# A change to a kernel

A Trainium2 kernel in raw Bass. Each change is traced through the code before it is run; then its result is given, and at the end why.

## The inputs

From the reference program:

~~~python
kernel_name = 'mk_prb_d1_jaxref_r4_d640e3'
~~~

The reference program's inputs, by name, type and shape:

~~~text
L0_attn_hidden_states: float32 [16, 512, 256]
L0_attn_up_w: float32 [512, 256]
L0_attn_gate_w: float32 [512, 256]
L0_attn_conv_w: float32 [512, 4]
L0_attn_conv_b: float32 [512]
L0_attn_q_w: float32 [64, 512]
L0_attn_k_w: float32 [64, 512]
L0_attn_g_w: float32 [64, 512]
L0_attn_g_b: float32 [64]
L0_attn_tau_w: float32 [64, 512]
L0_attn_tau_b: float32 [64]
L0_attn_ig_w1: float32 [16, 512]
L0_attn_ig_w2: float32 [512, 16]
L0_attn_ig_b2: float32 [512]
L0_attn_residual_weight: float32 [512]
L0_attn_norm_weight: float32 [512]
L0_attn_down_w: float32 [256, 512]
L0_ffn_w1_w: float32 [1024, 256]
L0_ffn_w1_s: float32 [1024]
L0_ffn_w2_w: float32 [1024, 256]
L0_ffn_w2_s: float32 [1024]
L0_ffn_h1_w: float32 [1024, 1024]
L0_ffn_h1_s: float32 [1024]
L0_ffn_h2_w: float32 [1024, 1024]
L0_ffn_h2_s: float32 [1024]
L0_ffn_w3_w: float32 [256, 1024]
L0_ffn_w3_s: float32 [256]
~~~

## The kernel

This version passes the check below. Parts that the changes do not touch are left out, as marked.

~~~python
from contextlib import ExitStack
import concourse.bass as bass
import numpy as np
from concourse import mybir
F32 = mybir.dt.float32
F32R = mybir.dt.float32r
ALU = mybir.AluOpType
ACT = mybir.ActivationFunctionType
P = 128
B, T, H = 16, 512, 256
DI, K, R, W = 512, 64, 16, 4
F = 1024
CH = 128
NC = 2
N = CH * NC
HALVES = T // N
HB, DB, FB = H // P, DI // P, F // P
LEVELS = 7
UP = CH // 2
EPS = 1e-5
# ... lines 21 to 23 left out
LOG_DEG = 10
# ... lines 25 to 28 left out
def log1p_ratio():
    e = (np.cos(np.pi * (np.arange(400) + 0.5) / 400) + 1) / 2
    c = np.polynomial.Chebyshev.fit(e, np.log1p(e) / e, LOG_DEG, domain=[0, 1])
    return [float(x) for x in c.convert(kind=np.polynomial.Polynomial).coef]
class Signal:
    def __init__(self, sem, per_half, primed=0):
        self.sem, self.n, self.primed = sem, per_half, primed
    def at(self, half, k=None):
        seq, place = half
# ... lines 38 to 44 stand in the diff
            return ctx.enter_context(nc.sbuf_tensor(name, shape, dt))
        def sig(name, per_half, primed=0):
            return Signal(ctx.enter_context(nc.semaphore(name)), per_half, primed)
# ... lines 48 to 58 left out
        convb_s = sb("convb_s", [P, DB])
        projb_s = sb("projb_s", [P, 1])
        projb_half = sb("projb_half", [P, 1])
        resw_s = sb("resw_s", [P, DB])
        normw_s = sb("normw_s", [P, DB])
        s1_s, s2_s = sb("s1_s", [P, FB]), sb("s2_s", [P, FB])
        sh1_s, sh2_s = sb("sh1_s", [P, FB]), sb("sh2_s", [P, FB])
# ... lines 66 to 81 stand in the diff
        shift = sb("shift", [P, DB, N])
        parth, partl = sb("parth", [P, DB, N], F32R), sb("partl", [P, DB, N], F32R)
# ... lines 84 to 105 stand in the diff
        stage_in = [sem(f"stage_in{i}") for i in range(SLOTS)]
        prep_act, prep_dve, prep_pe, prep_pool = sem("prep_act"), sem("prep_dve"), sem("prep_pe"), sem("prep_pool")
        x_in = [sem(f"x_in{i}") for i in range(HALVES)]
        x_out = [sem(f"x_out{i}") for i in range(HALVES)]
        up_mm, z_mm, l1_mm, gate_mm = sig("up_mm", 2), sig("z_mm", 1), sig("l1_mm", FB), sig("gate_mm", 2)
        xt_mm, ig_mm, pr_mm, dg_mm = sig("xt_mm", NC), sig("ig_mm", NC), sig("pr_mm", 1), sig("dg_mm", 1)
        lv_mm, kt_mm, ot_mm, su_mm = sig("lv_mm", NC), sig("kt_mm", 1), sig("ot_mm", NC), sig("su_mm", NC)
        h1_mm, h2_mm, dn_mm = sig("h1_mm", 4), sig("h2_mm", 4), sig("dn_mm", 1)
# ... lines 114 to 142 stand in the diff
        @block.sync
        def _(sp):
            sp.sem_inc(x_out[1], 16)
            sp.dma_start(xin[:, 0, :, :], x[0]).then_inc(x_in[0], 16)
# ... lines 147 to 196 left out
        def _(pe):
            def wide(o, pairs, start=True, stop=True):
                for i, (a, b) in enumerate(pairs):
                    mm = pe.matmul(o, a, b, start=start and i == 0, stop=stop and i == len(pairs) - 1)
                return mm
# ... lines 202 to 206 left out
            def fw(name, k, lo, hi):
                return wwhole[:, WHOLE[f"{name}{k}"], lo:hi]
# ... lines 209 to 215 left out
            def ln_transpose(me, first=False):
# ... lines 217 to 219 left out
                for h in range(HB):
                    for c in range(NC):
                        mm = pe.transpose(ab[2][:, h * N + c * CH:h * N + (c + 1) * CH], xn[:, c, h * P:(h + 1) * P], ident_s[:])
                mm.then_inc(ln_mm.sem, 1)
            ln_transpose((0, -1), True)
            def half(seq, p, last):
                me, prev = (seq, p), (seq, p - 1)
                xh, xl = xnth, xntl
                pe.wait_ge(ln_hi.sem, ln_hi.at(prev))
                pe.wait_ge(ln_lo.sem, ln_lo.at(prev))
                pe.wait_ge(prep_act, ready(["up"]))
                pe.wait_ge(prep_dve, ready(["up"]))
                for b in range(2):
                    pe.wait_ge(o_d.sem, o_d.at(prev, b + 1))
                    for m in (2 * b, 2 * b + 1):
                        pairs = []
                        for k in range(HB):
                            pairs += three(*split_w("up", k, m * P, (m + 1) * P, DI), xh[:, k, :], xl[:, k, :])
                        mm = wide(ab[b][:, (m % 2) * N:(m % 2 + 1) * N], pairs)
                    mm.then_inc(up_mm.sem, 1)
                pairs = []
                for k in range(HB):
                    pairs += three(combh[:, k, :], combl[:, k, :], xh[:, k, :], xl[:, k, :])
# ... lines 243 to 249 stand in the diff
                        pe.wait_ge(l1_d.sem, l1_d.at(me, m - 3))
                    for j, w in enumerate(("w1", "w2")):
                        pairs = []
                        for k in range(HB):
                            wb = fw(w, k, m * P, (m + 1) * P)
                            pairs += [(wb, xh[:, k, :]), (wb, xl[:, k, :])]
                        mm = wide(fb[m % 4][:, j * N:(j + 1) * N], pairs)
                    mm.then_inc(l1_mm.sem, 1)
                def gate(b):
# ... lines 259 to 265 stand in the diff
                            pairs += three(*split_w("gate", k, m * P, (m + 1) * P, DI), xh[:, k, :], xl[:, k, :])
                        mm = wide(ab[2 + b][:, (m % 2) * N:(m % 2 + 1) * N], pairs)
                    mm.then_inc(gate_mm.sem, 1)
                pe.wait_ge(prep_act, ready(["w11", "w21"]))
                pe.wait_ge(prep_dve, ready(["w11", "w21"]))
                for m in range(4):
                    layer1(m)
# ... lines 273 to 278 left out
                for c in range(NC):
                    pe.wait_ge(x_ev.sem, x_ev.at(me))
                    for d in range(DB):
                        mm = pe.transpose(ab[c][:, d * P:(d + 1) * P], xbuf[:, d, W - 1 + c * CH:W - 1 + (c + 1) * CH], ident_s[:])
# ... lines 283 to 289 left out
                for j in range(2):
# ... lines 291 to 294 left out
                    mm = wide(ab[2][:, j * N:(j + 1) * N], pairs)
# ... lines 296 to 300 left out
                def hidden(name, b, ih, il, done):
                    for m in (2 * b, 2 * b + 1):
                        pairs = []
                        for k in range(FB):
                            wb = fw(name, k, m * P, (m + 1) * P)
                            pairs += [(wb, ih[:, k, :]), (wb, il[:, k, :])]
                        mm = wide(fb[b][:, (m % 2) * N:(m % 2 + 1) * N], pairs)
                    mm.then_inc(done.sem, 1)
                for b in range(4):
                    pe.wait_ge(l1_d.sem, l1_d.at(me, b + 5))
                    hidden("h1", b, hid0h, hid0l, h1_mm)
# ... lines 312 to 323 stand in the diff
                    pe.wait_ge(v_d.sem, v_d.at(me, c + 1))
# ... lines 325 to 336 stand in the diff
                    carried = not (p == 0 and c == 0)
                    if carried:
                        pe.wait_ge(st_d.sem, st_d.at(me, 1) if c else st_d.at(prev, 2))
                        pe.wait_ge(qd_d.sem, qd_d.at(me))
                    for d in range(DB):
# ... lines 342 to 371 stand in the diff
                for c in range(NC):
                    t = slice(c * CH, (c + 1) * CH)
                    pairs = []
                    for k in range(DB):
                        wh, wl = split_w("down", k, 0, H, H)
# ... lines 377 to 392 stand in the diff
                    half(seq, p, False)
            for p in range(HALVES):
                half(B - 1, p, True)
        @block.scalar
        def _(act):
            act.wait_ge(const_in, 16 * len(CONSTS))
            def ln_high(me):
# ... lines 400 to 402 left out
                act.activation(xnth[:], ab[2][:].rearrange("p (h t) -> p h t", h=HB), ACT.Copy).then_inc(ln_hi.sem, 1)
            for n, name in enumerate(CHUNKS):
# ... lines 405 to 410 left out
                if name == "down":
                    for d in range(DB):
                        mul = act.activation(whi[:, SPLIT[name], d * H:(d + 1) * H], stage_slot(n)[:, d * H:(d + 1) * H], ACT.Copy,
                                             scale=normw_s[:, d:d + 1])
# ... lines 415 to 417 left out
                else:
                    act.activation(wwhole[:, WHOLE[name], 0:STAGE // 2], stage_slot(n)[:, 0:STAGE // 2], ACT.Copy).then_inc(prep_act, 1)
            def half(seq, p, last):
                me, prev = (seq, p), (seq, p - 1)
                for b in range(2):
                    act.wait_ge(up_mm.sem, up_mm.at(me, b + 1))
                    if b == 0:
                        act.wait_ge(halo_d.sem, halo_d.at(prev))
                    act.activation(xbuf[:, 2 * b:2 * b + 2, W - 1:], ab[b][:].rearrange("p (d t) -> p d t", d=2), ACT.Copy).then_inc(x_ev.sem, 1)
                act.wait_ge(z_mm.sem, z_mm.at(me))
                act.activation(zb[0:R, :], ab[2][0:R, 0:N], ACT.Copy).then_inc(z_ev.sem, 1)
                act.wait_ge(x_ev.sem, x_ev.at(me))
                for d in range(DB):
                    act.activation(shift[:, d, :], xbuf[:, d, 0:N], ACT.Identity, bias=convb_s[:, d:d + 1],
                                   scale=convw_s[:, d, 0:1]).then_inc(tap0.sem, 1)
                def high(src, dst, b, done):
# ... lines 434 to 486 stand in the diff
                        act.wait_ge(*free)
                    for j in range(2):
                        act.activation(raw[:, b % 2, j, :], fb[b][:, j * N:(j + 1) * N], ACT.Gelu,
                                       scale=scales[:, 2 * b + j:2 * b + j + 1]).then_inc(done.sem, 1)
                    act.wait_ge(done.sem, done.at(me, 2 * b + 2))
                    high(raw[:, b % 2, :, :], dst, b, done_hi)
                for b in range(4):
                    lo = (hid0_lo, b + 3) if b < 2 else (hid1_lo, b - 1)
                    gelu(h1_mm, sh1_s, hid1h, b, gelu1_d, hid1_hi, (lo[0].sem, lo[0].at(me, lo[1])))
                act.wait_ge(kt_mm.sem, kt_mm.at(me))
                act.wait_ge(rkn_d.sem, rkn_d.at(me))
                for c in range(NC):
                    act.activation(kdt[:, c, :], ab[2][:, c * K:(c + 1) * K], ACT.Copy, scale=rkn[:, c:c + 1]).then_inc(kd_ev.sem, 1)
# ... lines 500 to 511 stand in the diff
                    half(seq, p, False)
            for p in range(HALVES):
                half(B - 1, p, True)
        @block.vector
        def _(dve):
            poly = log1p_ratio()
            for s in (o_d, fin_d, msq_d, halo_d):
                dve.sem_inc(s.sem, s.primed)
            def low(dst, src, hi):
                return dve.tensor_tensor(dst, src, hi.bitcast(F32), ALU.subtract)
# ... lines 522 to 531 left out
            def variances(me):
# ... lines 533 to 536 left out
                dve.tensor_scalar(varp[:], mv[:, :, 1], EPS, None, ALU.add).then_inc(var_d.sem, 1)
            def normalise(me):
# ... lines 539 to 541 left out
                for c in range(NC):
                    ts = dve.tensor_scalar(xn[:, c, :], xin[:, nxt, c, :], mv[:, c, 0:1], rstd[:, c:c + 1], ALU.subtract, ALU.mult)
                ts.then_inc(xn_d.sem, 1)
            def ln_low(me):
                dve.wait_ge(ln_hi.sem, ln_hi.at(me))
                low(xntl[:], ab[2][:].rearrange("p (h t) -> p h t", h=HB), xnth[:]).then_inc(ln_lo.sem, 1)
            dve.wait_ge(const_in, 16 * len(CONSTS))
            for n, name in enumerate(CHUNKS):
# ... lines 550 to 555 stand in the diff
                    dve.wait_ge(stat_d.sem, stat_d.at((0, -1), 2))
                    variances((0, -1))
                    normalise((0, -1))
                    ln_low((0, -1))
# ... lines 560 to 573 left out
            def half(seq, p, last):
                me, prev = (seq, p), (seq, p - 1)
                def layer1(m):
                    if m >= 4:
                        dve.wait_ge(hid0_lo.sem, hid0_lo.at(me, m // 2 - 1))
                    dve.wait_ge(silu_d.sem, silu_d.at(me, m + 1))
                    dve.scalar_tensor_tensor(raw[:, (m // 2) % 2, m % 2, :], fb[m % 4][:, N:2 * N], s2_s[:, m:m + 1],
                                             silu1[:, m % 2, :], ALU.mult, ALU.mult).then_inc(l1_d.sem, 1)
                def hid0(b):
                    dve.wait_ge(hid0_hi.sem, hid0_hi.at(me, b + 1))
                    low(hid0l[:, 2 * b:2 * b + 2, :], raw[:, b % 2, :, :], hid0h[:, 2 * b:2 * b + 2, :]).then_inc(hid0_lo.sem, 1)
                def conv(j):
                    for d in range(DB):
                        if j == 1:
                            dve.wait_ge(tap0.sem, tap0.at(me, d + 1))
                        else:
# ... lines 590 to 611 stand in the diff
                    dve.wait_ge(xt_mm.sem, xt_mm.at(me, c + 1))
                    dve.scalar_tensor_tensor(v[:, c, :], tanhv[:, c, :], 1.0, ab[c][:], ALU.add, ALU.mult).then_inc(v_d.sem, 1)
                if p == HALVES - 1:
                    dve.memset(xbuf[:, :, 0:W - 1], 0.0).then_inc(halo_d.sem, 1)
                else:
                    dve.tensor_copy(xbuf[:, :, 0:W - 1], xbuf[:, :, N:N + W - 1]).then_inc(halo_d.sem, 1)
                step = [0]
                def done(ins):
                    step[0] += 1
                    ins.then_inc(gs.sem, 1)
# ... lines 622 to 638 stand in the diff
                done(dve.scalar_tensor_tensor(t4, bsum, poly[0], t4, ALU.add, ALU.mult))
# ... lines 640 to 645 stand in the diff
                dve.wait_ge(ln_d.sem, ln_d.at(me))
# ... lines 647 to 667 stand in the diff
                dve.wait_ge(dec_d.sem, dec_d.at(me))
                dve.tensor_tensor(t5, k_s, t5, ALU.mult).then_inc(kd_d.sem, 1)
                dve.tensor_tensor(t1, q_s, t1, ALU.mult).then_inc(qd_d.sem, 1)
                dve.wait_ge(lev_d.sem, lev_d.at(me))
                for i in range(LEVELS):
                    m = CH >> (i + 1)
                    lq = dve.tensor_tensor(levq[:, i, :].rearrange("p (b r) -> p b r", r=m), levels(lev[:, i, :], m)[:, :, 1, :],
# ... lines 675 to 686 stand in the diff
                    dve.scalar_tensor_tensor(mprod[:, c, :, :].rearrange("p l u -> p (l u)"), ab[c][:, 0:LEVELS * UP], rkn[:, c:c + 1],
                                             masks_s[:].rearrange("p l u -> p (l u)"), ALU.mult, ALU.mult).then_inc(mask_d.sem, 1)
                dve.wait_ge(mask_d.sem, mask_d.at(me))
                for i in range(LEVELS):
                    m = CH >> (i + 1)
                    dve.wait_ge(att_d.sem, att_d.at(me, NC + i))
                    upper = att[:].rearrange("p c (b u r) -> p c b u r", u=2, r=m)[:, :, :, 1, :]
                    dve.tensor_tensor(upper, upper, mprod[:, :, i, :].rearrange("p c (b r) -> p c b r", r=m), ALU.add).then_inc(att_d.sem, 1)
                def hidden_low(dst, hi, b, done_hi, done_lo):
                    dve.wait_ge(done_hi.sem, done_hi.at(me, b + 1))
                    low(dst[:, 2 * b:2 * b + 2, :], raw[:, b % 2, :, :], hi[:, 2 * b:2 * b + 2, :]).then_inc(done_lo.sem, 1)
                for b in range(4):
                    hidden_low(hid1l, hid1h, b, hid1_hi, hid1_lo)
                if not (last and p == HALVES - 1):
                    statistics(me)
                    dve.wait_ge(stat_d.sem, stat_d.at(me, 2))
                def outputs(c):
                    t = slice(c * CH, (c + 1) * CH)
                    dve.wait_ge(ot_mm.sem, ot_mm.at(me, c + 1))
                    for d in range(DB):
# ... lines 707 to 746 stand in the diff
                    half(seq, p, False)
            for p in range(HALVES):
                half(B - 1, p, True)
def kernel(**inputs):
    import numpy as _np
# ... lines 752 to 760 left out
    up, w3 = a["attn_up_w"], blocks(a["ffn_w3_w"])
# ... lines 762 to 770 left out
    masks = _np.zeros((P, LEVELS, UP), _np.float32)
# ... lines 772 to 775 left out
    arrays = {
# ... lines 777 to 782 left out
        "projb": _np.concatenate([a["attn_g_b"], a["attn_tau_b"]])[:, None],
        "resw": columns(a["attn_residual_weight"]),
        "normw": columns(a["attn_norm_weight"]),
        "s1": columns(a["ffn_w1_s"]), "s2": columns(a["ffn_w2_s"]),
        "sh1": columns(a["ffn_h1_s"]), "sh2": columns(a["ffn_h2_s"]),
# ... lines 788 to 794 stand in the diff
    for name, v in arrays.items():
        arrays[name] = v = _np.ascontiguousarray(v)
        args.append(nc.dram_tensor(name, v.shape, _mybir.dt.from_np(v.dtype), kind="ExternalInput").ap())
    args[0] = args[0].rearrange("b h c p d -> (b h) p c d")
    out = nc.dram_tensor("out", (B, HALVES, NC, P, H), F32, kind="ExternalOutput").ap()
# ... lines 800 to 802 left out
~~~

## The check

Each version is built for the chip and then run in the instruction-level simulator with its race detector on. The run must end, and the outputs must be finite and agree with the reference within bounds. A version can fail by a data race, a semaphore race, a deadlock, NaN or inf, wrong values, a read of memory that it has not written, or a refusal by the build. The simulator fills memory that was never written with NaN and refuses most reads of bytes that still belong to an earlier tile.

## Change 1, to the kernel above

~~~diff
--- before.py
+++ after.py
@@ -38,7 +38,7 @@
         k = self.n if k is None else k
         return seq * (HALVES * self.n) + (place * self.n + k + self.primed)
 def layer_program(nc, x, stage_w, ig1t, ig2t, convw, convb, projb, resw, normw, s1, s2, sh1, sh2, s3, ident,
-                  masks, restart, out):
+                  masks, out):
     ctx = ExitStack()
     with ctx:
         def sb(name, shape, dt=F32):
@@ -66,16 +66,16 @@
         s3_s = sb("s3_s", [P, H])
         ident_s = sb("ident_s", [P, P])
         masks_s = sb("masks_s", [P, LEVELS, UP])
-        restart_s = sb("restart_s", [K, N])
-        ones = sb("ones", [P, 1])
+        ones = sb("ones", [P, CH])
+        pair_ones = sb("pair_ones", [P, NC])
         minus_half = sb("minus_half", [P, NC])
         xin = sb("xin", [P, HALVES, NC, H])
         xnth, xntl = sb("xnth", [P, HB, N], F32R), sb("xntl", [P, HB, N], F32R)
         hid0h, hid0l = sb("hid0h", [P, FB, N], F32R), sb("hid0l", [P, FB, N], F32R)
         hid1h, hid1l = sb("hid1h", [P, FB, N], F32R), sb("hid1l", [P, FB, N], F32R)
-        mixed = sb("mixed", [P, NC * LEVELS * UP])
-        silu1 = mixed[:, 0:2 * N].rearrange("p (a t) -> p a t", a=2)
-        mprod = mixed[:].rearrange("p (c l u) -> p c l u", c=NC, l=LEVELS)
+        mixed = sb("mixed", [P, 4 * N])
+        silu1 = mixed[:].rearrange("p (a t) -> p a t", a=4)
+        mprod = mixed[:, 0:NC * LEVELS * UP].rearrange("p (c l u) -> p c l u", c=NC, l=LEVELS)
         ffn = mixed[:, 0:NC * H].rearrange("p (c h) -> p c h", c=NC)
         raw = sb("raw", [P, 2, 2, N])
         xbuf = sb("xbuf", [P, DB, W - 1 + N])
@@ -84,22 +84,23 @@
         sgate = sb("sgate", [P, DB, N])
         zb = sb("zb", [R + 1, N])
         v = sb("v", [P, NC, DI])
-        small = sb("small", [K, 8, N])
-        work = sb("work", [P, LEVELS * N + LEVELS * N // 2])
+        small = sb("small", [P, 8, CH])
+        work = sb("work", [P, DB * N + NC * H + N])
         tanhv = work[:, 0:NC * DI].rearrange("p (c d) -> p c d", c=NC)
-        lev = work[0:K, 0:LEVELS * N].rearrange("p (l t) -> p l t", l=LEVELS)
-        levq = work[0:K, LEVELS * N:LEVELS * N + LEVELS * N // 2].rearrange("p (l t) -> p l t", l=LEVELS)
+        lev = work[:, 0:LEVELS * CH].rearrange("p (l t) -> p l t", l=LEVELS)
+        levq = work[:, LEVELS * CH:LEVELS * (CH + UP)].rearrange("p (l t) -> p l t", l=LEVELS)
         sq = work[:, 0:DB * N].rearrange("p (d t) -> p d t", d=DB)
         xn = work[:, DB * N:DB * N + NC * H].rearrange("p (c h) -> p c h", c=NC)
+        sqsum = work[:, DB * N + NC * H:]
         att = sb("att", [P, NC, CH])
-        state = sb("state", [K, DI])
+        state = sb("state", [P, DI])
         kdt = sb("kdt", [P, NC, K])
         stats = sb("stats", [P, NC, 6])
         mv = sb("mv", [P, NC, 2])
         varp, rstd = sb("varp", [P, NC]), sb("rstd", [P, NC])
         ssk, rkn = sb("ssk", [P, NC]), sb("rkn", [P, NC])
         msq, rms = sb("msq", [P, NC]), sb("rms", [P, NC])
-        nbt, decay = sb("nbt", [K, NC]), sb("decay", [K, NC])
+        nbt, decay = sb("nbt", [P, 1]), sb("decay", [P, 1])
         fb = [ctx.enter_context(nc.psum_tensor(f"fb{i}", [P, 512], F32)) for i in range(4)]
         ab = [ctx.enter_context(nc.psum_tensor(f"ab{i}", [P, 512], F32)) for i in range(4)]
         const_in = sem("const_in")
@@ -114,29 +115,36 @@
         rs_mm, ln_mm, w3_mm = sig("rs_mm", 1), sig("ln_mm", 1, 1), sig("w3_mm", 1)
         x_ev, z_ev, tap0, silu_d = sig("x_ev", 2), sig("z_ev", 1), sig("tap0", DB), sig("silu_d", FB)
         hid0_hi, gate_ev, shift_d, shift_hi = sig("hid0_hi", 4), sig("gate_ev", 2), sig("shift_d", 1), sig("shift_hi", 1)
-        tanh_d, qk_ev, exp_d, ln_d, it_d = sig("tanh_d", NC), sig("qk_ev", 4), sig("exp_d", 2), sig("ln_d", 1), sig("it_d", 1)
-        lev_d, dec_d, kd_ev = sig("lev_d", 1), sig("dec_d", 4), sig("kd_ev", NC)
+        tanh_d, qk_ev, exp_d, ln_d, it_d = sig("tanh_d", NC), sig("qk_ev", 4 * NC), sig("exp_d", 2), sig("ln_d", 1), sig("it_d", 1)
+        lev_d, dec_d, kd_ev = sig("lev_d", 1), sig("dec_d", 3), sig("kd_ev", NC)
         gelu1_d, hid1_hi, gelu2_d, hid2_hi = sig("gelu1_d", FB), sig("hid1_hi", 4), sig("gelu2_d", FB), sig("hid2_hi", 4)
         sq_d, xg_hi, ln_hi = sig("sq_d", 1), sig("xg_hi", 1), sig("ln_hi", 1, 1)
         conv_d, l1_d, hid0_lo, shift_lo = sig("conv_d", DB * (W - 1)), sig("l1_d", FB), sig("hid0_lo", 4), sig("shift_lo", 1)
         halo_d = sig("halo_d", 1, 1)
-        v_d, gs = sig("v_d", NC), sig("gs", LOG_DEG + 14)
+        v_d, gs = sig("v_d", NC), sig("gs", LOG_DEG + 14 + 2 * (NC - 1))
         levarg_d, levq_d, levk_d, kd_d, qd_d = sig("levarg_d", 1), sig("levq_d", 1), sig("levk_d", 1), sig("kd_d", 1), sig("qd_d", 1)
         ss_d, att_d, mask_d = sig("ss_d", 1), sig("att_d", LEVELS + 2), sig("mask_d", NC)
         st_d, o_d, xg_d, xg_lo = sig("st_d", NC), sig("o_d", NC, NC), sig("xg_d", 1), sig("xg_lo", 1)
+        sqsum_d = sig("sqsum_d", 1)
         hid1_lo, hid2_lo = sig("hid1_lo", 4), sig("hid2_lo", 4)
         msq_d, fin_d, stat_d, var_d, xn_d, ln_lo = (sig("msq_d", 1, 1), sig("fin_d", 4, 4), sig("stat_d", 3, 3),
                                                     sig("var_d", 1, 1), sig("xn_d", 1, 1), sig("ln_lo", 1, 1))
         rkn_d, rms_d, rstd_d = sig("rkn_d", 1), sig("rms_d", 1), sig("rstd_d", 1, 1)
+        G_ABS = 2 * NC + 1
+        G_POLY = G_ABS + LOG_DEG
         q_s, k_s, bsum, t1, t2, t3, t4, t5 = (small[:, i, :] for i in range(8))
         CONSTS = [(ig1w, ig1t), (ig2w, ig2t), (convw_s, convw), (convb_s, convb), (projb_s, projb), (resw_s, resw),
                   (normw_s, normw), (s1_s, s1), (s2_s, s2), (sh1_s, sh1), (sh2_s, sh2), (s3_s, s3), (ident_s, ident),
-                  (masks_s, masks), (restart_s, restart)]
+                  (masks_s, masks)]
         def ready(names):
             return max(CHUNKS.index(n) for n in names) + 1
         def stage_slot(n):
             return (sgate[:].rearrange("p d t -> p (d t)"), shift[:].rearrange("p d t -> p (d t)"),
                     v[:].rearrange("p c d -> p (c d)"), raw[:].rearrange("p a b t -> p (a b t)"))[n % SLOTS]
+        def rows(c):
+            return slice(c * K, (c + 1) * K)
+        def own(c):
+            return ab[3 - c][:, P:P + CH]
         def levels(ap, m):
             return ap.rearrange("p (b u r) -> p b u r", u=2, r=m)
         block = ctx.enter_context(nc.Block())
@@ -243,7 +251,7 @@
                 wide(ab[2][0:R, 0:N], pairs).then_inc(z_mm.sem, 1)
                 def layer1(m):
                     if m == 0:
-                        pe.wait_ge(fin_d.sem, fin_d.at(prev))
+                        pe.wait_ge(fin_d.sem, fin_d.at(prev, 1))
                     elif m == 1:
                         pe.wait_ge(msq_d.sem, msq_d.at(prev))
                     elif m >= 4:
@@ -259,7 +267,7 @@
                     if b == 0:
                         pe.wait_ge(z_ev.sem, z_ev.at(me))
                     else:
-                        pe.wait_ge(fin_d.sem, fin_d.at(prev, 2))
+                        pe.wait_ge(fin_d.sem, fin_d.at(prev))
                     for m in (2 * b, 2 * b + 1):
                         pairs = []
                         for k in range(HB):
@@ -312,12 +320,9 @@
                 pe.wait_ge(gs.sem, gs.at(me))
                 pe.wait_ge(qk_ev.sem, qk_ev.at(me))
                 pe.wait_ge(tanh_d.sem, tanh_d.at(me, 2))
-                for c in range(NC):
-                    t = slice(c * CH, (c + 1) * CH)
-                    pe.matmul(ab[3][:, c * CH:(c + 1) * CH], k_s[:, t], q_s[:, t], start=True, stop=True)
-                for c in range(NC):
-                    t = slice(c * CH, (c + 1) * CH)
-                    mm = pe.matmul(ab[3][:, N + c:N + c + 1], t4[:, t], ones[0:K, :], start=True, stop=True)
+                pe.matmul(ab[3][:, N:N + NC], t4, pair_ones[:], start=True, stop=True)
+                for c in range(NC):
+                    mm = pe.matmul(own(c), k_s[rows(c), :], q_s[rows(c), :], start=True, stop=True)
                 mm.then_inc(dg_mm.sem, 1)
                 pe.wait_ge(kd_d.sem, kd_d.at(me))
                 for c in range(NC):
@@ -325,12 +330,9 @@
                     pe.wait_ge(levq_d.sem, levq_d.at(me))
                     pe.wait_ge(levk_d.sem, levk_d.at(me))
                     for i in range(LEVELS):
-                        mm = pe.matmul(ab[c][:, i * UP:(i + 1) * UP], lev[:, i, c * CH:(c + 1) * CH],
-                                       levq[:, i, c * UP:(c + 1) * UP], start=True, stop=True)
+                        mm = pe.matmul(ab[c][:, i * UP:(i + 1) * UP], lev[rows(c), i, :], levq[rows(c), i, :], start=True, stop=True)
                     mm.then_inc(lv_mm.sem, 1)
-                for c in range(NC):
-                    mm = pe.transpose(ab[2][:, c * K:(c + 1) * K], t5[:, c * CH:(c + 1) * CH], ident_s[0:K, 0:K])
-                mm.then_inc(kt_mm.sem, 1)
+                pe.transpose(ab[2][:, 0:P], t5, ident_s[:]).then_inc(kt_mm.sem, 1)
                 def outputs(c):
                     pe.wait_ge(mask_d.sem, mask_d.at(me, c + 1))
                     pe.wait_ge(att_d.sem, att_d.at(me))
@@ -342,30 +344,36 @@
                         mm = pe.matmul(ab[c][:, d * CH:(d + 1) * CH], v[:, c, d * P:(d + 1) * P], att[:, c, :],
                                        start=True, stop=not carried)
                         if carried:
-                            mm = pe.matmul(ab[c][:, d * CH:(d + 1) * CH], state[:, d * P:(d + 1) * P],
-                                           t1[:, c * CH:(c + 1) * CH], start=False, stop=True)
+                            mm = pe.matmul(ab[c][:, d * CH:(d + 1) * CH], state[rows(c), d * P:(d + 1) * P], t1[rows(c), :],
+                                           start=False, stop=True)
                     mm.then_inc(ot_mm.sem, 1)
                     pe.wait_ge(kd_ev.sem, kd_ev.at(me))
-                    pe.matmul(ab[3 - c][0:K, :], kdt[:, c, :], v[:, c, :], start=True, stop=True).then_inc(su_mm.sem, 1)
-                pe.wait_ge(hid1_hi.sem, hid1_hi.at(me))
-                pe.wait_ge(hid1_lo.sem, hid1_lo.at(me))
+                    pe.matmul(ab[3 - c][rows(c), :], kdt[:, c, :], v[:, c, :], start=True, stop=True).then_inc(su_mm.sem, 1)
                 pe.wait_ge(prep_act, ready(["h27"]))
                 pe.wait_ge(prep_dve, ready(["h27"]))
                 for b in range(4):
                     pe.wait_ge(gelu1_d.sem, gelu1_d.at(me, 2 * b + 2))
+                    if b == 0:
+                        pe.wait_ge(hid1_hi.sem, hid1_hi.at(me))
+                        pe.wait_ge(hid1_lo.sem, hid1_lo.at(me))
                     hidden("h2", b, hid1h, hid1l, h2_mm)
-                    if b in (0, 1):
-                        outputs(b)
+                    if b in (1, 2):
+                        outputs(b - 1)
                 if not (last and p == HALVES - 1):
                     ln_transpose(me)
-                pe.wait_ge(sq_d.sem, sq_d.at(me))
-                pe.wait_ge(gelu2_d.sem, gelu2_d.at(me, 4))
-                for c in range(NC):
-                    for d in range(DB):
-                        mm = pe.matmul(fb[1][:, c:c + 1], sq[:, d, c * CH:(c + 1) * CH], ones[:], start=(d == 0), stop=(d == DB - 1))
-                mm.then_inc(rs_mm.sem, 1)
                 pe.wait_ge(prep_act, ready(["w31"]))
                 pe.wait_ge(prep_dve, ready(["w31"]))
+                for ks, b in ((range(FB - 2), 3), (range(FB - 2, FB), 4)):
+                    pe.wait_ge(hid2_hi.sem, hid2_hi.at(me, b))
+                    pe.wait_ge(hid2_lo.sem, hid2_lo.at(me, b))
+                    for c in range(NC):
+                        t = slice(c * CH, (c + 1) * CH)
+                        pairs = []
+                        for k in ks:
+                            wb = fw("w3", k // 4, (k % 4) * H, (k % 4 + 1) * H)
+                            pairs += [(hid0h[:, k, t], wb), (hid0l[:, k, t], wb)]
+                        mm = wide(fb[0][:, c * H:(c + 1) * H], pairs, start=(b == 3), stop=(b == 4))
+                mm.then_inc(w3_mm.sem, 1)
                 pe.wait_ge(xg_hi.sem, xg_hi.at(me))
                 pe.wait_ge(xg_lo.sem, xg_lo.at(me))
                 pe.wait_ge(st_d.sem, st_d.at(me, 1))
@@ -377,16 +385,11 @@
                         pairs += [(parth[:, k, t], wh), (partl[:, k, t], wh), (parth[:, k, t], wl)]
                     mm = wide(ab[3][:, c * H:(c + 1) * H], pairs)
                 mm.then_inc(dn_mm.sem, 1)
-                pe.wait_ge(hid2_hi.sem, hid2_hi.at(me))
-                pe.wait_ge(hid2_lo.sem, hid2_lo.at(me))
-                for c in range(NC):
-                    t = slice(c * CH, (c + 1) * CH)
-                    pairs = []
-                    for k in range(FB):
-                        wb = fw("w3", k // 4, (k % 4) * H, (k % 4 + 1) * H)
-                        pairs += [(hid0h[:, k, t], wb), (hid0l[:, k, t], wb)]
-                    mm = wide(fb[0][:, c * H:(c + 1) * H], pairs)
-                mm.then_inc(w3_mm.sem, 1)
+                pe.wait_ge(sqsum_d.sem, sqsum_d.at(me))
+                pe.wait_ge(gelu2_d.sem, gelu2_d.at(me, 4))
+                for c in range(NC):
+                    mm = pe.matmul(fb[1][:, c:c + 1], sqsum[:, c * CH:(c + 1) * CH], ones[:, 0:1], start=True, stop=True)
+                mm.then_inc(rs_mm.sem, 1)
             pe.wait_ge(prep_pool, 4)
             with pe.Fori(0, B - 1) as seq:
                 for p in range(HALVES):
@@ -434,53 +437,59 @@
                     act.activation(dst[:, 2 * b:2 * b + 2, :], src, ACT.Copy).then_inc(done.sem, 1)
                 def silu(m):
                     act.wait_ge(l1_mm.sem, l1_mm.at(me, m + 1))
-                    if m >= 2:
-                        act.wait_ge(l1_d.sem, l1_d.at(me, m - 1))
-                    act.activation(silu1[:, m % 2, :], fb[m % 4][:, 0:N], ACT.Silu, scale=s1_s[:, m:m + 1]).then_inc(silu_d.sem, 1)
+                    if m >= 4:
+                        act.wait_ge(l1_d.sem, l1_d.at(me, m - 3))
+                    act.activation(silu1[:, m % 4, :], fb[m % 4][:, 0:N], ACT.Silu, scale=s1_s[:, m:m + 1]).then_inc(silu_d.sem, 1)
                 def hid0(b):
                     act.wait_ge(l1_d.sem, l1_d.at(me, 2 * b + 2))
                     high(raw[:, b % 2, :, :], hid0h, b, hid0_hi)
+                def gate(b):
+                    act.wait_ge(gate_mm.sem, gate_mm.at(me, b + 1))
+                    act.activation(sgate[:, 2 * b:2 * b + 2, :], ab[2 + b][:].rearrange("p (d t) -> p d t", d=2), ACT.Silu).then_inc(gate_ev.sem, 1)
                 for m in range(4):
                     silu(m)
-                    if m == 3:
-                        hid0(0)
-                for b in range(2):
-                    act.wait_ge(gate_mm.sem, gate_mm.at(me, b + 1))
-                    act.activation(sgate[:, 2 * b:2 * b + 2, :], ab[2 + b][:].rearrange("p (d t) -> p d t", d=2), ACT.Silu).then_inc(gate_ev.sem, 1)
+                gate(0)
+                act.wait_ge(conv_d.sem, conv_d.at(me))
+                act.activation(shift[:], shift[:], ACT.Silu).then_inc(shift_d.sem, 1)
+                gate(1)
+                act.wait_ge(shift_d.sem, shift_d.at(me))
+                act.activation(parth[:], shift[:], ACT.Copy).then_inc(shift_hi.sem, 1)
+                hid0(0)
+                hid0(1)
                 for m in range(4, FB):
                     silu(m)
-                    if m % 2:
-                        hid0(m // 2 - 1)
-                act.wait_ge(conv_d.sem, conv_d.at(me))
-                act.activation(shift[:], shift[:], ACT.Silu).then_inc(shift_d.sem, 1)
-                act.wait_ge(shift_d.sem, shift_d.at(me))
-                act.activation(parth[:], shift[:], ACT.Copy).then_inc(shift_hi.sem, 1)
-                hid0(3)
-                for c in range(NC):
+                for c in range(NC):
+                    if c == 1:
+                        hid0(2)
                     act.wait_ge(ig_mm.sem, ig_mm.at(me, c + 1))
                     act.activation(tanhv[:, c, :], ab[2 + c][:], ACT.Tanh, scale=0.5).then_inc(tanh_d.sem, 1)
+                hid0(3)
                 act.wait_ge(pr_mm.sem, pr_mm.at(me))
-                act.activation(t3, ab[2][K:P, N:2 * N], ACT.Tanh, bias=projb_half[K:P, :], scale=0.5).then_inc(qk_ev.sem, 1)
-                act.activation(k_s, ab[2][K:P, 0:N], ACT.Copy).then_inc(qk_ev.sem, 1)
-                act.wait_ge(gs.sem, gs.at(me, 2))
-                act.activation(q_s, ab[2][0:K, 0:N], ACT.Copy, scale=0.5 * K ** -0.5).then_inc(qk_ev.sem, 1)
+                for c in range(NC):
+                    act.activation(t3[rows(c), :], ab[2][K:P, N + c * CH:N + (c + 1) * CH], ACT.Tanh, bias=projb_half[K:P, :],
+                                   scale=0.5).then_inc(qk_ev.sem, 1)
                 act.preload_act_table_set("natural_log_exp_and_others")
-                act.wait_ge(gs.sem, gs.at(me, 3))
+                for c in range(NC):
+                    act.activation(k_s[rows(c), :], ab[2][K:P, c * CH:(c + 1) * CH], ACT.Copy).then_inc(qk_ev.sem, 1)
+                act.wait_ge(gs.sem, gs.at(me, 2 * NC))
+                for c in range(NC):
+                    act.activation(q_s[rows(c), :], ab[2][0:K, c * CH:(c + 1) * CH], ACT.Copy, scale=0.5 * K ** -0.5).then_inc(qk_ev.sem, 1)
+                act.wait_ge(gs.sem, gs.at(me, G_ABS))
                 act.activation(t4, t4, ACT.Exp).then_inc(exp_d.sem, 1)
                 act.activation(t5, t1, ACT.Exp, scale=-1.0).then_inc(exp_d.sem, 1)
-                act.wait_ge(gs.sem, gs.at(me, 3 + LOG_DEG + 4))
+                act.wait_ge(gs.sem, gs.at(me, G_POLY + 4))
                 act.activation(t5, t5, ACT.Ln).then_inc(ln_d.sem, 1)
-                act.activation(t4, ab[2][K:P, 0:N], ACT.Square).then_inc(qk_ev.sem, 1)
-                act.wait_ge(gs.sem, gs.at(me, 3 + LOG_DEG + 8))
+                act.wait_ge(gs.sem, gs.at(me, G_POLY + 8))
                 act.activation(t2, t2, ACT.Exp).then_inc(it_d.sem, 1)
-                act.wait_ge(gs.sem, gs.at(me, LOG_DEG + 13))
+                act.wait_ge(gs.sem, gs.at(me, G_POLY + 10))
                 act.activation(t1, bsum, ACT.Exp, scale=-1.0).then_inc(dec_d.sem, 1)
-                for c in range(NC):
-                    t = slice(c * CH, (c + 1) * CH)
-                    act.activation(t5[:, t], bsum[:, t], ACT.Exp, bias=nbt[:, c:c + 1]).then_inc(dec_d.sem, 1)
+                act.activation(t5, bsum, ACT.Exp, bias=nbt[:]).then_inc(dec_d.sem, 1)
                 act.activation(decay[:], nbt[:], ACT.Exp).then_inc(dec_d.sem, 1)
+                for c in range(NC):
+                    act.activation(t4[rows(c), :], ab[2][K:P, c * CH:(c + 1) * CH], ACT.Square).then_inc(qk_ev.sem, 1)
                 act.wait_ge(levarg_d.sem, levarg_d.at(me))
                 act.activation(lev[:], lev[:], ACT.Exp, scale=-1.0).then_inc(lev_d.sem, 1)
+                act.preload_act_table_set("gelu_and_others")
                 def gelu(mm, scales, dst, b, done, done_hi, free):
                     act.wait_ge(mm.sem, mm.at(me, b + 1))
                     if free is not None:
@@ -500,12 +509,12 @@
                 for b in range(4):
                     lo = (hid1_lo, b + 3) if b < 2 else (hid2_lo, b - 1)
                     gelu(h2_mm, sh2_s, hid0h, b, gelu2_d, hid2_hi, (lo[0].sem, lo[0].at(me, lo[1])))
-                    if b == 2:
-                        act.wait_ge(xg_d.sem, xg_d.at(me))
-                        act.activation(sq[:], sgate[:], ACT.Square).then_inc(sq_d.sem, 1)
-                        act.activation(parth[:], sgate[:], ACT.Copy).then_inc(xg_hi.sem, 1)
                 if not (last and p == HALVES - 1):
                     ln_high(me)
+                act.wait_ge(xg_d.sem, xg_d.at(me))
+                act.activation(parth[:], sgate[:], ACT.Copy).then_inc(xg_hi.sem, 1)
+                act.activation(sq[:], sgate[:], ACT.Square).then_inc(sq_d.sem, 1)
+                act.preload_act_table_set("silu_and_others")
             act.wait_ge(prep_dve, len(CHUNKS))
             with act.Fori(0, B - 1) as seq:
                 for p in range(HALVES):
@@ -550,6 +559,9 @@
                 if name == "comb":
                     dve.wait_ge(prep_pe, 1)
                     dve.wait_ge(prep_act, 1)
+                    for c in range(NC):
+                        for col in range(NC):
+                            dve.memset(pair_ones[rows(c), col:col + 1], float(c == col))
                     dve.tensor_scalar(projb_half[:], projb_s[:], 0.5, None, ALU.mult)
                     low(combl[:], ab[0][:, 0:HB * R].rearrange("p (h r) -> p h r", h=HB), combh[:]).then_inc(prep_dve, 1)
                     statistics((0, -1))
@@ -590,22 +602,19 @@
                             dve.wait_ge(conv_d.sem, conv_d.at(me, (j - 2) * DB + d + 1))
                         dve.scalar_tensor_tensor(shift[:, d, :], xbuf[:, d, j:j + N], convw_s[:, d, j:j + 1], shift[:, d, :],
                                                  ALU.mult, ALU.add).then_inc(conv_d.sem, 1)
-                layer1(0)
-                layer1(1)
-                conv(1)
-                layer1(2)
-                layer1(3)
-                conv(2)
+                for j in range(1, W):
+                    conv(j)
+                for m in range(4):
+                    layer1(m)
+                dve.wait_ge(shift_hi.sem, shift_hi.at(me))
+                low(partl[:], shift[:], parth[:]).then_inc(shift_lo.sem, 1)
                 hid0(0)
                 layer1(4)
                 layer1(5)
                 hid0(1)
-                conv(3)
                 layer1(6)
                 layer1(7)
                 hid0(2)
-                dve.wait_ge(shift_hi.sem, shift_hi.at(me))
-                low(partl[:], shift[:], parth[:]).then_inc(shift_lo.sem, 1)
                 hid0(3)
                 for c in range(NC):
                     dve.wait_ge(tanh_d.sem, tanh_d.at(me, c + 1))
@@ -622,17 +631,20 @@
                 def need(k):
                     dve.wait_ge(gs.sem, gs.at(me, k))
                 dve.wait_ge(pr_mm.sem, pr_mm.at(me))
-                dve.wait_ge(qk_ev.sem, qk_ev.at(me, 1))
-                zg = ab[2][0:K, N:2 * N]
-                done(dve.tensor_scalar(t1, zg, projb_s[0:K, :], 0.0, ALU.add, ALU.max))
-                done(dve.tensor_scalar(t2, zg, projb_s[0:K, :], 0.0, ALU.add, ALU.min))
-                need(2)
+                dve.wait_ge(tanh_d.sem, tanh_d.at(me))
+                for c in range(NC):
+                    done(dve.tensor_scalar(t1[rows(c), :], ab[2][0:K, N + c * CH:N + (c + 1) * CH], projb_s[0:K, :], 0.0, ALU.add, ALU.max))
+                for c in range(NC):
+                    done(dve.tensor_scalar(t2[rows(c), :], ab[2][0:K, N + c * CH:N + (c + 1) * CH], projb_s[0:K, :], 0.0, ALU.add, ALU.min))
+                need(2 * NC)
                 done(dve.tensor_tensor(t4, t2, t1, ALU.subtract))
+                assert step[0] == G_ABS
                 dve.wait_ge(exp_d.sem, exp_d.at(me, 1))
                 done(dve.tensor_scalar(bsum, t4, poly[LOG_DEG], None, ALU.mult))
                 for i in range(LOG_DEG - 1, 0, -1):
                     need(step[0])
                     done(dve.scalar_tensor_tensor(bsum, bsum, poly[i], t4, ALU.add, ALU.mult))
+                assert step[0] == G_POLY
                 need(step[0])
                 dve.wait_ge(exp_d.sem, exp_d.at(me, 2))
                 done(dve.scalar_tensor_tensor(t5, bsum, poly[0], t5, ALU.add, ALU.mult))
@@ -640,6 +652,7 @@
                 need(step[0])
                 done(dve.tensor_tensor(bsum, t4, t1, ALU.add))
                 done(dve.tensor_tensor(t5, t5, t1, ALU.add))
+                dve.wait_ge(qk_ev.sem, qk_ev.at(me, NC))
                 done(dve.tensor_scalar(t3, t3, 1.0, 0.5, ALU.add, ALU.mult))
                 need(step[0])
                 done(dve.tensor_tensor(t1, bsum, t3, ALU.mult))
@@ -647,21 +660,18 @@
                 done(dve.tensor_tensor(t2, t5, t2, ALU.add))
                 need(step[0])
                 done(dve.tensor_tensor(t2, t2, t3, ALU.mult))
-                done(dve.tensor_tensor_scan(bsum, restart_s[:], t1, 0.0, ALU.mult, ALU.add))
+                done(dve.tensor_tensor_scan(bsum, ones[:], t1, 0.0, ALU.mult, ALU.add))
                 need(step[0])
-                for c in range(NC):
-                    e = (c + 1) * CH - 1
-                    neg = dve.tensor_scalar(nbt[:, c:c + 1], bsum[:, e:e + 1], -1.0, None, ALU.mult)
-                done(neg)
+                done(dve.tensor_scalar(nbt[:], bsum[:, CH - 1:CH], -1.0, None, ALU.mult))
                 for i in range(LEVELS):
                     m = CH >> (i + 1)
                     bl, ll = levels(bsum, m), levels(lev[:, i, :], m)
-                    mid = bl[:, :, 0, m - 1:m].to_broadcast([K, N // (2 * m), m])
+                    mid = bl[:, :, 0, m - 1:m].to_broadcast([P, CH // (2 * m), m])
                     dve.tensor_tensor(ll[:, :, 0, :], mid, bl[:, :, 0, :], ALU.subtract)
                     arg = dve.tensor_tensor(ll[:, :, 1, :], bl[:, :, 1, :], mid, ALU.subtract)
                 arg.then_inc(levarg_d.sem, 1)
                 dve.wait_ge(it_d.sem, it_d.at(me))
-                dve.wait_ge(qk_ev.sem, qk_ev.at(me, 3))
+                dve.wait_ge(qk_ev.sem, qk_ev.at(me, 3 * NC))
                 done(dve.tensor_tensor(k_s, k_s, t2, ALU.mult))
                 need(step[0])
                 assert step[0] == gs.n
@@ -675,12 +685,12 @@
                                            levels(q_s, m)[:, :, 1, :], ALU.mult)
                 lq.then_inc(levq_d.sem, 1)
                 dve.wait_ge(levq_d.sem, levq_d.at(me))
-                dve.tensor_tensor(lev[:], lev[:], k_s.unsqueeze(1).to_broadcast([K, LEVELS, N]), ALU.mult).then_inc(levk_d.sem, 1)
+                dve.tensor_tensor(lev[:], lev[:], k_s.unsqueeze(1).to_broadcast([P, LEVELS, CH]), ALU.mult).then_inc(levk_d.sem, 1)
                 dve.wait_ge(dg_mm.sem, dg_mm.at(me))
                 dve.tensor_scalar(ssk[:], ab[3][:, N:N + NC], KEPS2, None, ALU.max).then_inc(ss_d.sem, 1)
                 dve.wait_ge(rkn_d.sem, rkn_d.at(me))
                 for c in range(NC):
-                    dve.scalar_tensor_tensor(att[:, c, :], ab[3][:, c * CH:(c + 1) * CH], rkn[:, c:c + 1], ident_s[:],
+                    dve.scalar_tensor_tensor(att[:, c, :], own(c), rkn[:, c:c + 1], ident_s[:],
                                              ALU.mult, ALU.mult).then_inc(att_d.sem, 1)
                 for c in range(NC):
                     dve.wait_ge(lv_mm.sem, lv_mm.at(me, c + 1))
@@ -707,40 +717,47 @@
                         o = dve.scalar_tensor_tensor(shift[:, d, t], shift[:, d, t], resw_s[:, d:d + 1], ab[c][:, d * CH:(d + 1) * CH],
                                                      ALU.mult, ALU.add)
                     o.then_inc(o_d.sem, 1)
+                def update(c):
                     dve.wait_ge(su_mm.sem, su_mm.at(me, c + 1))
-                    new = ab[3 - c][0:K, :]
+                    new = ab[3 - c][rows(c), :]
                     if p == 0 and c == 0:
-                        dve.tensor_copy(state[:], new).then_inc(st_d.sem, 1)
+                        dve.tensor_copy(state[rows(1), :], new).then_inc(st_d.sem, 1)
                     else:
                         dve.wait_ge(st_d.sem, st_d.at(me, 1) if c else st_d.at(prev, 2))
-                        dve.scalar_tensor_tensor(state[:], state[:], decay[:, c:c + 1], new, ALU.mult, ALU.add).then_inc(st_d.sem, 1)
+                        dve.scalar_tensor_tensor(state[rows(1 - c), :], state[rows(c), :], decay[rows(c), :], new, ALU.mult,
+                                                 ALU.add).then_inc(st_d.sem, 1)
                 outputs(0)
+                update(0)
                 if not (last and p == HALVES - 1):
                     variances(me)
+                hidden_low(hid0l, hid0h, 0, hid2_hi, hid2_lo)
+                if not (last and p == HALVES - 1):
                     normalise(me)
-                hidden_low(hid0l, hid0h, 0, hid2_hi, hid2_lo)
+                hidden_low(hid0l, hid0h, 1, hid2_hi, hid2_lo)
                 outputs(1)
                 dve.wait_ge(o_d.sem, o_d.at(me))
                 dve.tensor_tensor(sgate[:], sgate[:], shift[:], ALU.mult).then_inc(xg_d.sem, 1)
-                hidden_low(hid0l, hid0h, 1, hid2_hi, hid2_lo)
+                update(1)
+                hidden_low(hid0l, hid0h, 2, hid2_hi, hid2_lo)
+                hidden_low(hid0l, hid0h, 3, hid2_hi, hid2_lo)
+                if not (last and p == HALVES - 1):
+                    ln_low(me)
                 dve.wait_ge(xg_hi.sem, xg_hi.at(me))
                 low(partl[:], sgate[:], parth[:]).then_inc(xg_lo.sem, 1)
-                for b in (2, 3):
-                    hidden_low(hid0l, hid0h, b, hid2_hi, hid2_lo)
-                if not (last and p == HALVES - 1):
-                    ln_low(me)
-                dve.wait_ge(rs_mm.sem, rs_mm.at(me))
-                dve.tensor_scalar(msq[:], fb[1][:, 0:NC], 1.0 / DI, EPS, ALU.mult, ALU.add).then_inc(msq_d.sem, 1)
-                dve.wait_ge(dn_mm.sem, dn_mm.at(me))
-                dve.wait_ge(rms_d.sem, rms_d.at(me))
-                for c in range(NC):
-                    dve.scalar_tensor_tensor(xin[:, p, c, :], ab[3][:, c * H:(c + 1) * H], rms[:, c:c + 1], xin[:, p, c, :],
-                                             ALU.mult, ALU.add).then_inc(fin_d.sem, 1)
+                dve.wait_ge(sq_d.sem, sq_d.at(me))
+                dve.tensor_reduce(sqsum, sq.rearrange("p d t -> p t d"), mybir.AxisListType.X, ALU.add).then_inc(sqsum_d.sem, 1)
                 dve.wait_ge(w3_mm.sem, w3_mm.at(me))
                 dve.tensor_tensor(ffn[:], fb[0][:].rearrange("p (c h) -> p c h", c=NC), s3_s[:].unsqueeze(1).to_broadcast([P, NC, H]),
                                   ALU.mult).then_inc(fin_d.sem, 1)
-                dve.wait_ge(fin_d.sem, fin_d.at(me, 3))
+                dve.wait_ge(fin_d.sem, fin_d.at(me, 1))
                 dve.tensor_tensor(xin[:, p, :, :], xin[:, p, :, :], ffn[:], ALU.add).then_inc(fin_d.sem, 1)
+                dve.wait_ge(rs_mm.sem, rs_mm.at(me))
+                dve.tensor_scalar(msq[:], fb[1][:, 0:NC], 1.0 / DI, EPS, ALU.mult, ALU.add).then_inc(msq_d.sem, 1)
+                dve.wait_ge(fin_d.sem, fin_d.at(me, 2))
+                dve.wait_ge(rms_d.sem, rms_d.at(me))
+                for c in range(NC):
+                    dve.scalar_tensor_tensor(xin[:, p, c, :], ab[3][:, c * H:(c + 1) * H], rms[:, c:c + 1], xin[:, p, c, :],
+                                             ALU.mult, ALU.add).then_inc(fin_d.sem, 1)
             dve.wait_ge(prep_act, len(CHUNKS))
             with dve.Fori(0, B - 1) as seq:
                 for p in range(HALVES):
@@ -788,7 +805,6 @@
         "s3": _np.broadcast_to(a["ffn_w3_s"], (P, H)),
         "ident": _np.eye(P, dtype=_np.float32),
         "masks": masks,
-        "restart": _np.broadcast_to((_np.arange(N) % CH != 0).astype(_np.float32), (K, N)),
     }
     nc = _bacc.Bacc("TRN2", target_bir_lowering=False, num_devices=1, dynamic_dma_scratch_size=1024)
     args = []
~~~

### Trace

1. The hunks, in order.
 - Constants: `restart` goes; `ones` grows to [P, CH]; `pair_ones` is new.
 - `mixed` becomes [P, 4*N], so `silu1` has 4 slots.
 - `small`, `lev`, `levq`, `state`, `nbt` and `decay` become 128-partition, chunk c on `rows(c)`. `sqsum` is new in `work`.
 - Signals: `qk_ev` 8, `dec_d` 3, `gs` 26, `sqsum_d` 1. `own(c)` is `ab[3 - c][:, 128:256]`.
 - PE: `fin_d` waits shift; dg uses `pair_ones` and `own`; one transpose goes to `ab[2][:, 0:P]`; outputs follow h2 groups 1 and 2; w3 is split over k and moved ahead of down; rs reads `sqsum`.
 - ACT: silu, gate, hid0 and gating are reordered; table preloads are added.
 - DVE: the `pair_ones` memsets, conv first, gating per chunk, a separate `update(c)`, a new tail order.
 - Host: `restart` is removed.

2. `gs` count. Two t1 and two t2 writes make 4, and the subtract makes 5 = `G_ABS`. One scale plus nine steps give 15 = `G_POLY`. The old base was 13 of 24 and the new one is 15 of 26, so the ACT waits at +4, +8 and +10 hit the same instructions as the old 17, 21 and 23.

3. `qk_ev`. ACT increments t3 (2), k (4), q (6), Square (8). DVE waits for 2 before `t3`, for 6 before `k_s`, and PE for 8. Square now writes `t4` after ACT has waited for `gs` 25, past the reads of `t4` in the polynomial and softplus. `dec_d` counts t1, t5 and decay: 3.

4. `ones` as scan operand and `pair_ones`: who writes them before the read? `pair_ones` is memset on DVE before the `comb` increment of `prep_dve`. The four memsets give column c ones on `rows(c)`, so `t4` against it yields each chunk's sum of squares. The `ones` write is on a left-out line; PE waits `prep_pool` 4 before the first half's later work, and DVE reaches the scan only after `xt_mm` from that PE stream.

5. State rotation. Can chunk 1 read the wrong rows? p=0, c=0 writes `state[rows(1)]`; c=1 reads `rows(1)` with `decay[rows(1)]` and `ab[2][rows(1)]`, and writes `rows(0)`; p=1, c=0 reads `rows(0)`. PE reads `state[rows(c)]` under the same st_d values. `update(c)` overwrites `rows(1 - c)`, and the earlier PE reader of those rows has been covered by `ot_mm`. The rotation holds.

6. Deadlock in the new orders. ACT's `hid0(0)` needs l1_d 2, and DVE does layer1(0..3) before waiting for `shift_hi`; ACT reaches that copy after `gate(1)`, which needs PE and the previous half's fin_d. `silu(7)` needs l1_d 4. `hid0(2)` needs l1_d 6, whose layer1(5) needs hid0_lo 1, from `hid0(0)`. In the tail, w3 stage one needs hid2_lo 3, issued after `outputs(1)` and `update(1)`, both of which PE serves in h2 groups 2 and earlier. ACT copies `xg_hi` after `ln_high`, whose transposes PE issues before w3. No cycle appears in the printed lines.

7. `fin_d`: ffn 1, xin add 2, two final writes 4. layer1(0) needs `fb[0]` free, hence fin_d 1. Gate 1 writes `ab[3]`, hence 4. rs into `fb[1]` waits for `gelu2_d` 4, and layer1(1) waits `msq_d`. These match the buffers.

8. `own(1)` sits in `ab[2]`, the bank of `pe.transpose(ab[2][:, 0:P], t5, ident_s[:])`. DVE issues levk, then `ssk`, waits `rkn_d`, and reads `own(1)` for `att`. PE's transpose comes after waits on kd_d, v_d, levq_d and levk_d and the level matmuls; none waits for `att_d`. Columns 0:128 and 128:256 are disjoint, but TensorE may write a bank and quadrants that VectorE reads. The Trainium skill's PSUM page says such a pair collides when it meets in time. The level matmuls, 14 of them, stand between, so an actual overlap depends on timing; the order itself is open. This stays a possible fault.

9. w3 accumulation, with numbers. `fb[0]` is one 512-column fp32 bank; c=0 owns columns 0:256 and c=1 owns 256:512, each with M = 128, all four quadrants. The loop is `for ks, b in ((range(FB - 2), 3), (range(FB - 2, FB), 4))`, with c inside it, and `start=(b == 3), stop=(b == 4)`; `wide` passes `start=start and i == 0`.
 - b=3, c=0: the first matmul starts, clears the bank's bits, writes columns 0:256; 11 more add (k 0 to 5, hi and lo).
 - b=3, c=1: the first matmul has start again, in the same bank.
 - b=4, c=0: four matmuls for k 6 and 7, start False.
 - b=4, c=1: likewise.

10. Does the second start harm c=0? The skill's PSUM page states that a first-of-group matmul clears the written bits of the whole 2 KiB bank on the quadrants it writes, and that a later matmul without it overwrites where the bit is clear. After b=3, c=1, the bits of columns 0:256 are clear and those of 256:512 set. So in b=4, c=0 the k=6 hi matmul overwrites the partial sum of k 0 to 5 in columns 0:256; the next three add. Chunk 1's columns keep all eight k.

11. Did the removed form avoid this? It ran all k for c=0 before c=1 started; clearing bits of a finished sum leaves its data intact. No line between the stages evacuates `fb[0]`: the only reader, `ffn`, waits for `w3_mm`, after both stages. So the first chunk of every half gets a feed-forward term made of k 6 and 7 alone, times `s3`, added to `xin`. On a chip, by that page, the numbers stay finite and differ by most of the sum.

12. Weighing. The lost partial sums in `fb[0]` follow on every schedule, from the instruction order on PE alone. The unordered `ab[2]` bank sharing is second and depends on how it is detected. The forecast is finite outputs that disagree with the reference, with a PSUM bank conflict as the main alternative.

Verdict before the run: it gives wrong values (chance of passing: 12 in 100).

### Result

The version failed with a data race.

~~~text
PsumBankConflict: PSUM bank conflict (core 0): DVE READ(ab2) and the earlier PE WRITE(ab2) both use PSUM bank 6, partitions 0-31, and nothing orders them: the earlier instruction is PE instruction #310 and engine DVE is only synchronized with PE instructions through #295.
Prior Instruction I-639 :  PE Matmult out=[dt.float32@ab2_set:[[512, 128], [1, 128]]] in=[dt.float32@ident_s_set:[[128, 128], [1, 128]], dt.float32@small_set+896:[[1024, 128], [1, 128]]] start_tensor_calc=True stop_tensor_calc=True is_transpose=True tile_size=(128, 128) tile_position=(0, 0)  update:S[kt_mm]++1
Current Instruction I-3681 : DVE TensorScalarPtr out=[dt.float32@att_set+128:[[256, 128], [1, 128]]] in=[dt.float32@ab2_set+128:[[512, 128], [1, 128]], dt.float32@rkn_set+1:[[2, 128], [1, 1]], dt.float32@ident_s_set:[[128, 128], [1, 128]]] op0=AluOpType.mult reverse0=False op1=AluOpType.mult reverse1=False apply_transpose=False is_tensor_scalar_addr=False is_scalar_tensor_tensor=True is_tensor_tensor_scan=False negate_second_output=False  update:S[att_d]++1
~~~

## Trying a fix

Step 8 found it: PE #310, the `t5` transpose, writes `ab2` while I-3681 reads `own(1)`; DVE is synchronized only through #295. The repair orders PE behind `att_d` NC. By the PSUM page, steps 9 to 11 hold too. `silu(0)` can also overwrite `ffn` after `fin_d` 1, before its add reads it.

~~~diff
--- before.py
+++ after.py
@@ -252,5 +252,5 @@
                 def layer1(m):
                     if m == 0:
-                        pe.wait_ge(fin_d.sem, fin_d.at(prev, 1))
+                        pe.wait_ge(fin_d.sem, fin_d.at(prev, 2))
                     elif m == 1:
                         pe.wait_ge(msq_d.sem, msq_d.at(prev))
@@ -333,4 +333,5 @@
                         mm = pe.matmul(ab[c][:, i * UP:(i + 1) * UP], lev[rows(c), i, :], levq[rows(c), i, :], start=True, stop=True)
                     mm.then_inc(lv_mm.sem, 1)
+                pe.wait_ge(att_d.sem, att_d.at(me, NC))
                 pe.transpose(ab[2][:, 0:P], t5, ident_s[:]).then_inc(kt_mm.sem, 1)
                 def outputs(c):
@@ -364,9 +365,9 @@
                 pe.wait_ge(prep_act, ready(["w31"]))
                 pe.wait_ge(prep_dve, ready(["w31"]))
-                for ks, b in ((range(FB - 2), 3), (range(FB - 2, FB), 4)):
-                    pe.wait_ge(hid2_hi.sem, hid2_hi.at(me, b))
-                    pe.wait_ge(hid2_lo.sem, hid2_lo.at(me, b))
-                    for c in range(NC):
-                        t = slice(c * CH, (c + 1) * CH)
+                for c in range(NC):
+                    t = slice(c * CH, (c + 1) * CH)
+                    for ks, b in ((range(FB - 2), 3), (range(FB - 2, FB), 4)):
+                        pe.wait_ge(hid2_hi.sem, hid2_hi.at(me, b))
+                        pe.wait_ge(hid2_lo.sem, hid2_lo.at(me, b))
                         pairs = []
                         for k in ks:
~~~

Both `own` reads precede the transpose; they need `dg_mm` and `rkn_d`, neither held behind it, so no cycle arises. With c outermost, chunk 0 finishes all eight k before chunk 1 starts in `fb[0]`, and each keeps its split at k 6. `fin_d` 2 covers the `ffn` add before `silu(0)`. Counts stay unchanged. The left-out waits of `ln_transpose` likely protect `update(1)`; they and the preloads remain the risk. Chance of passing: 80 in 100.

The patched version passed the check.

The pass confirms that `att_d` 2 ahead of the transpose orders the pair without a deadlock, a real cure. The `fin_d` 2 wait and the `c`-outer `w3` loop were not tested alone, and the chip was not tried. The transpose gives up its overlap with the `att` reads, and chunk 1's first `w3` stage now waits for all of chunk 0. What the forecast says of `rkn_d` and `ln_transpose` rests on left-out lines.

## Why change 1 failed

The deciding rule, in the message and the Trainium skill's PSUM page, is per bank and quadrant, not per address. Before the change the diagonal products went to `ab[3]` and the transposes to `ab[2]`; separate banks protected them. On that page a TensorE write meeting a VectorE read raises an error and mostly spoils the read, so on a chip an overlap of the two in time would end in that error and most likely in wrong values.

The trace in hindsight. Step 8 found the exact pair, then said "an actual overlap depends on timing; the order itself is open" and left it "a possible fault". Step 12 ranked it below the `fb[0]` sum. What went unchecked is how the check decides: it runs with a race detector, so the missing wait sufficed. The pair also comes earlier in the half than `w3`, `ffn` and any output comparison.

Step 8 listed PE's waits but did not observe that DVE has already posted them all before reading `own(1)`. ACT's `kdt` read of `ab[2]` is not a second such pair. In the failing version the h1 `gelu` calls before it wait for `hid1_lo` up to 2, which DVE posts only after both `att` reads. In the patched version `kt_mm` itself comes after those reads.

Steps 9 to 11 name a second fault that the PSUM page supports: chunk 1's start clears chunk 0's bits in `fb[0]`. Its effect was not run. The patched version lacks it, since chunk 0's eight k are all summed before chunk 1 starts.

Step 7 matched `fin_d` 1 to `fb[0]` alone. `silu1` and `ffn` share `mixed`, and the printed waits do not order `silu(0)` behind the add that reads `ffn`. The patched version waits for `fin_d` 2; no run isolated this.

To carry over. When a change moves a matmul output into a PSUM bank that another PE write uses, find for each reader the last PE instruction its waits cover; any later PE write to that bank and quadrant that no wait, direct or through another engine, orders behind the reader is already a failure of this check, even on disjoint columns.
